# A change to a kernel

A Trainium2 kernel in Tile. Each change is traced through the code before it is run; then its result is given, and at the end why.

## The inputs

From the reference program:

~~~python
kernel_name = 'mk_flamingo_gated_d4_seqx_r4_4b5ea9'
~~~

The reference program's inputs, by name, type and shape:

~~~text
x: float32 [4, 512, 256]
ctx_1024: float32 [4, 64, 256]
mask_BxS_ff1: float32 [4, 512]
mask_BxS2_ik0: int32 [4, 64]
g_xattn: float32 [4]
g_ffn: float32 [4]
L0_xattn_Wf: float32 [256, 256]
L0_xattn_Wh: float32 [256, 256]
L0_xattn_b_att: float32 [256]
L0_xattn_v: float32 [256]
L0_xattn_W_ih0: float32 [1024, 512]
L0_xattn_W_hh0: float32 [1024, 256]
L0_xattn_b_ih0: float32 [1024]
L0_xattn_b_hh0: float32 [1024]
L0_xattn_W_ih1: float32 [1024, 256]
L0_xattn_W_hh1: float32 [1024, 256]
L0_xattn_b_ih1: float32 [1024]
L0_xattn_b_hh1: float32 [1024]
L0_ffn_w1: float32 [8, 256, 1024]
L0_ffn_b1: float32 [8, 1024]
L0_ffn_w2: float32 [8, 1024, 256]
L0_ffn_b2: float32 [8, 256]
L0_ffn_wr: float32 [256, 8]
L0_ffn_br: float32 [8]
L1_xattn_Wq_c: float32 [256, 256]
L1_xattn_bq_c: float32 [256]
L1_xattn_Wk_s: float32 [256, 256]
L1_xattn_bk_s: float32 [256]
L1_xattn_Wv_s: float32 [256, 256]
L1_xattn_bv_s: float32 [256]
L1_xattn_Wq_s: float32 [256, 256]
L1_xattn_bq_s: float32 [256]
L1_xattn_Wk_c: float32 [256, 256]
L1_xattn_bk_c: float32 [256]
L1_xattn_Wv_c: float32 [256, 256]
L1_xattn_bv_c: float32 [256]
L1_xattn_Wg: float32 [256, 512]
L1_xattn_bg: float32 [256]
L1_ffn_router_w: float32 [256, 8]
L1_ffn_w1: float32 [8, 256, 512]
L1_ffn_w3: float32 [8, 256, 512]
L1_ffn_w2: float32 [8, 512, 256]
L2_xattn_Ws: float32 [256, 256]
L2_xattn_W: float32 [256, 256]
L2_xattn_w: float32 [256, 1]
L2_xattn_b: float32 [1, 256]
L2_xattn_Wcw: float32 [1, 256]
L2_xattn_bcw: float32 [1]
L2_xattn_Wcb: float32 [1, 256]
L2_xattn_bcb: float32 [1]
L2_ffn_Wr: float32 [256, 8]
L2_ffn_br: float32 [8]
L2_ffn_W1: float32 [8, 256, 1024]
L2_ffn_b1: float32 [8, 1024]
L2_ffn_W2: float32 [8, 1024, 256]
L2_ffn_b2: float32 [8, 256]
L3_xattn_Wq: float32 [1024, 256]
L3_xattn_Wk: float32 [1024, 256]
L3_xattn_Wv: float32 [1024, 256]
L3_xattn_Wo: float32 [256, 1024]
L3_xattn_bo: float32 [256]
L3_ffn_rhs: float32 [256, 256]
~~~

## The kernel

This version passes the check below. Parts that the changes do not touch are left out, as marked.

~~~python
from collections import deque
from contextlib import ExitStack
import numpy as np
import concourse.bass as bass
import concourse.tile as tile
from concourse import bass_isa, mybir
from concourse._compat import with_exitstack
from concourse.bass import ds, ts
from concourse.masks import make_identity
FP = mybir.dt.float32
BF = mybir.dt.bfloat16
I32 = mybir.dt.int32
AF = mybir.ActivationFunctionType
ALU = mybir.AluOpType
AX = mybir.AxisListType
PSUM = bass.MemoryType.PSUM
P = 128
NB, S, D = 4, 512, 256
SC = 64
NT = NB * S
NJ = NT // P
TPB = S // P
TB = 64
NBLK = S // TB
KD = D // P
NE = 8
SLOT_A, SLOT_B, SLOT_C = 1, 2, 2
ROUND = 1.5 * 2.0**23
F_MOE = (1024, 512, 1024)
class Net:
    def __init__(self, ctx, tc, a):
        self.tc, self.nc, self.a = tc, tc.nc, a
        nc = self.nc
        keep = ctx.enter_context(tc.tile_pool(name="keep", bufs=1))
        self.keep = keep
        self.xtok = keep.tile([P, NJ, D], FP, name="xtok")
        xv = a["x"].rearrange("(j p) d -> p j d", p=P)
        for b in range(NB):
            nc.sync.dma_start(self.xtok[:, ts(b, TPB), :], xv[:, ts(b, TPB), :])
        self.ident = keep.tile([P, P], FP, name="ident")
        make_identity(nc, self.ident)
        self.eps = keep.tile([P, 1], FP, name="eps")
        nc.vector.memset(self.eps, 1e-5)
        graw = keep.tile([P, 2, 4], FP, name="graw")
        nc.sync.dma_start(graw[:, 0, :], a["g_xattn"].partition_broadcast(P))
        nc.sync.dma_start(graw[:, 1, :], a["g_ffn"].partition_broadcast(P))
        self.gate = keep.tile([P, 2, 4], FP, name="gate")
        nc.scalar.activation(self.gate, graw, AF.Tanh)
        self.before = keep.tile([P, NE, NE], FP, name="before")
        nc.gpsimd.memset(self.before, 1.0)
        nc.gpsimd.affine_select(
# ... lines 52 to 64 stand in the diff
        with self.tc.tile_pool(name="ctxp", bufs=1) as pool, self.tc.tile_pool(
            name="ctxps", bufs=2, space=PSUM
        ) as psp:
            c = pool.tile([P, 2, D], FP, name="c")
            nc.sync.dma_start(c, self.a["ctx"].rearrange("(h p) d -> p h d", p=P))
            for k in range(KD):
                ps = psp.tile([P, 2, P], FP, name="ps")
                for h in range(2):
                    nc.tensor.transpose(ps[:, h, :], c[:, h, ts(k, P)], self.ident)
                nc.vector.tensor_copy(self.ctxT[:, k, :], ps.rearrange("p h s -> p (h s)"))
    def fetch(self, part=None):
        nc, a = self.nc, self.a
        for part in (part,) if part else ("up", "down"):
            if not self.coming[part]:
                continue
            layer, e = self.coming[part].popleft()
            if part == "down":
                w = self.weights.tile([P, F_MOE[layer] // P, D], FP, name=f"down_{layer}_{e}", tag="down")
# ... lines 83 to 95 stand in the diff
        assert got[:2] == (layer, e)
        return got[2]
def mm(nc, out, pairs):
    pairs = list(pairs)
    for i, (l, r) in enumerate(pairs):
        nc.tensor.matmul(out, lhsT=l, rhs=r, start=i == 0, stop=i == len(pairs) - 1)
def bc(ap, axis, n):
    ap = ap.unsqueeze(axis)
    shape = list(ap.shape)
    shape[axis] = n
    return ap.to_broadcast(shape)
class Later:
# ... lines 108 to 111 left out
    def __init__(self, net):
        self.net = net
        self.queues = {e: {k: deque() for k in self.KINDS} for e in self.ENGINES}
        self.step = self.place = 0
        self.lag = True
        self.taken = {k: deque(maxlen=n) for k, n in self.BUFFERS.items()}
        self.table = None
    def add(self, engine, fn, after=(), cost=1.0, kind="bulk", takes=(), frees=()):
# ... lines 120 to 127 left out
    def ready(self, task):
# ... lines 129 to 135 left out
        for t in needs:
            if t["at"] is None:
                return False
            step, place = t["at"]
# ... lines 140 to 144 left out
    def fill(self, engine, budget):
# ... lines 146 to 171 left out
def lstm(net):
    tc, nc, a = net.tc, net.nc, net.a
    with ExitStack() as st:
        big = st.enter_context(tc.tile_pool(name="l_big", bufs=1))
# ... lines 176 to 180 left out
        w["w1"] = w1 = big.tile([P, 2, 8, P], FP, name="w1")
        w["b1"] = b1 = big.tile([P, 8], FP, name="b1")
# ... lines 183 to 188 left out
        w["gate"] = big.tile([P, 1], FP, name="hgate")
        w["spare"] = big.tile([P, 2], FP, name="spare")
        with tc.tile_pool(name="l_set", bufs=1) as pool, tc.tile_pool(
            name="l_setps", bufs=2, space=PSUM
        ) as psp:
# ... lines 194 to 198 left out
            ones = pool.tile([P, P], FP, name="ones")
# ... lines 200 to 219 left out
            nc.gpsimd.affine_select(
                out=own, in_=own, compare_op=ALU.is_ge, fill=0.0, base=0,
                pattern=[[128, 2], [-64, NB]], channel_multiplier=1,
            )
            nc.gpsimd.affine_select(
                out=own, in_=own, compare_op=ALU.is_ge, fill=0.0, base=63,
                pattern=[[-128, 2], [64, NB]], channel_multiplier=-1,
# ... lines 227 to 243 left out
            nc.gpsimd.tensor_scalar_mul(w["gate"], net.gate[:, 0, 0:1], 0.5)
            for c in range(2):
                ps = psp.tile([P, 512], FP, name="ps")
# ... lines 247 to 253 left out
                    ps = psp.tile([P, 256], FP, name="ps")
# ... lines 255 to 264 left out
        ctx = dict(
            one=st.enter_context(tc.tile_pool(name="l_one", bufs=1)),
            two=st.enter_context(tc.tile_pool(name="l_two", bufs=2)),
            step=st.enter_context(tc.tile_pool(name="l_step", bufs=2)),
            ps=st.enter_context(tc.tile_pool(name="l_ps", bufs=1, space=PSUM)),
            up=st.enter_context(tc.tile_pool(name="l_up", bufs=2, space=PSUM)),
            down=st.enter_context(tc.tile_pool(name="l_down", bufs=2, space=PSUM)),
        )
        recurrence(net, w, ctx)
def recurrence(net, w, pools):
    nc = net.nc
    one, two, psp = pools["one"], pools["two"], pools["ps"]
    later = Later(net)
    moe0 = load_moe0(net, one)
    ps = {
        "a": psp.tile([P, 64], FP, name="psa"),
        "f": psp.tile([P, 256], FP, name="psf"),
        "r": [psp.tile([P, SC], FP, name=f"psr{p}") for p in range(2)],
    }
# ... lines 284 to 313 left out
    dst = xb[i] = pools["two"].tile([P, KD, NB, P], FP, name="xb")
# ... lines 315 to 319 left out
            box["xn"] = pools["two"].tile([P, D], FP, name="xn")
# ... lines 321 to 324 left out
        def turn(box=box):
            box["ps"] = pools["up"].tile([P, KD, P], FP, name="ps_xt", tag="up")
            for k in range(KD):
                yield nc.tensor.transpose(box["ps"][:, k, :], box["xn"][:, ts(k, P)], net.ident)
# ... lines 329 to 343 left out
                        box["ps"] = pools["up"].tile([P, 2, 256], FP, name="ps_ge", tag="up")
# ... lines 345 to 356 left out
                ge[n] = pools["two"].tile([P, 1024], FP, name="ge")
# ... lines 358 to 362 left out
    sel = net.ident.rearrange("p (b t) -> p b t", b=NB)[:, :, t % 32]
# ... lines 364 to 375 left out
    m["b1"] = pool.tile([P, NE, 8], FP, name="m0_b1")
    nc.sync.dma_start(m["b1"], a["L0_b1"])
    m["b2"] = pool.tile([NE, D], FP, name="m0_b2")
# ... lines 379 to 382 left out
    one, two, up, down = pools["one"], pools["two"], pools["up"], pools["down"]
    box = {}
    add = later.add
    def chain(*a, **k):
        return later.add(*a, kind="chain", **k)
# ... lines 388 to 402 left out
                        cell["ps"] = up.tile([P, 2, 256], FP, name="ps_c", tag="up")
# ... lines 404 to 444 left out
        def turn(p=p, cell=cell):
            cell["ps"] = up.tile([P, 2, P], FP, name="ps_ht", tag="up")
            for c in range(2):
                yield nc.tensor.transpose(
                    cell["ps"][:, c, :], box["g"][:, c, ts(p, P)], net.ident
                )
# ... lines 451 to 458 left out
                box["st"] = two.tile([P, 2, 6], FP, name="st")
# ... lines 460 to 464 left out
        p1 = chain("DVE", lambda put=put: put(1), [t, loaded], 0.5, frees=[("up", t)])
# ... lines 466 to 476 left out
            cell["xn"] = two.tile([P, D], FP, name="xn")
# ... lines 478 to 481 left out
        def turn(cell=cell):
            cell["ps"] = up.tile([P, KD, P], FP, name="ps_xt", tag="up")
            for k in range(KD):
                yield nc.tensor.transpose(cell["ps"][:, k, :], cell["xn"][:, ts(k, P)], net.ident)
# ... lines 486 to 493 left out
        box["pr"] = up.tile([P, 2, NE], FP, name="ps_route", tag="up")
# ... lines 495 to 501 left out
    def tile(name, *shape):
        box[name] = two.tile([P, *shape], FP, name=f"r_{name}")
        return box[name]
    v, N2 = nc.vector, (2, NE)
    steps = [
        lambda: v.tensor_add(tile("lg", *N2), box["pr"], bc(m["br"], 1, 2)),
        lambda: v.tensor_reduce(tile("mx", 2), box["lg"], AX.X, ALU.max),
        lambda: v.tensor_sub(tile("e", *N2), box["lg"], bc(box["mx"], 2, NE)),
        "exp",
        lambda: v.tensor_tensor(tile("over", *N2, NE), bc(box["e"], 2, NE), bc(box["e"], 3, NE), ALU.is_gt),
        lambda: v.tensor_tensor(tile("same", *N2, NE), bc(box["e"], 2, NE), bc(box["e"], 3, NE), ALU.is_equal),
        lambda: v.tensor_mul(box["same"], box["same"], bc(net.before, 1, 2)),
        lambda: v.tensor_add(box["over"], box["over"], box["same"]),
        lambda: v.tensor_reduce(tile("rank", *N2), box["over"], AX.X, ALU.add),
        lambda: v.scalar_tensor_tensor(tile("two", *N2), box["rank"], 1.5, box["e"], ALU.is_lt, ALU.mult),
        lambda: v.tensor_reduce(tile("den", 2), box["two"], AX.X, ALU.add),
        lambda: v.reciprocal(box["den"], box["den"]),
        lambda: v.scalar_tensor_tensor(box["two"], box["rank"], 0.5, box["e"], ALU.is_lt, ALU.mult),
        lambda: v.tensor_mul(tile("comb", *N2), box["two"], bc(box["den"], 2, NE)),
        lambda: v.tensor_scalar_mul(box["comb"], box["comb"], net.gate[:, 1, 0:1]),
# ... lines 522 to 527 left out
    def turn():
        box["pc"] = up.tile([NE, 2, P], FP, name="ps_ct", tag="up")
        for p in range(2):
            yield nc.tensor.transpose(box["pc"][:, p, :], box["comb"][:, p, :], net.ident)
# ... lines 532 to 534 left out
    comb = last
# ... lines 536 to 540 left out
            cell["ps"] = down.tile([P, D], FP, name="ps_b2", tag="down")
# ... lines 542 to 546 left out
            yield nc.vector.tensor_add(xj, xj, cell["ps"])
# ... lines 548 to 557 left out
                    cell["ps"] = up.tile([P, 2, 256], FP, name="ps_up", tag="up")
# ... lines 559 to 576 left out
    def second(e, ex):
        gs = []
        for p in range(2):
            cell = {}
            def part(f, p=p, cell=cell):
                if "down" not in ex:
                    ex["down"] = net.take("down", 0, e)
                if not cell:
                    cell["ps"] = down.tile([P, D], FP, name="ps_down", tag="down")
                yield nc.tensor.matmul(
                    cell["ps"], lhsT=ex["h"][:, f, ts(p, P)], rhs=ex["down"][:, f, :],
                    start=f == 0, stop=f == 7,
                )
            def put(p=p, cell=cell):
                xj = box["xh"][:, p, :]
                yield nc.vector.scalar_tensor_tensor(
                    xj, cell["ps"], box["comb"][:, p, e : e + 1], xj, ALU.mult, ALU.add
                )
            gs.append(([lambda f=f, part=part: part(f) for f in range(8)], put))
        return gs
# ... lines 597 to 620 left out
        for part, e, task in (
            ("up", ph, last_u if ph < NE else None), ("down", ph - 1, last_d if ph else None)
        ):
# ... lines 624 to 717 left out
def weave(main, side, ratio):
    due = 0.0
    for _ in main:
        due += ratio
        while due >= 1:
            due -= 1
            next(side, None)
    for _ in side:
        pass
def run(pieces):
    for _ in pieces:
        pass
def chain(*gens):
    for g in gens:
        yield from g
class InOrder:
    def __init__(self, tc, engine):
        self.tc, self.engine = tc, engine
# ... lines 736 to 738 left out
class Ordered:
    def __init__(self, tc):
        self.nc, self.tensor = tc.nc, InOrder(tc, tc.nc.tensor)
    def __getattr__(self, name):
        return getattr(self.nc, name)
class Tail:
    def __init__(self, net, ctx):
        tc = net.tc
        self.net, self.nc = net, Ordered(tc)
        self.norm_pool = ctx.enter_context(tc.tile_pool(name="t_norm", bufs=2))
        self.moe_pool = ctx.enter_context(tc.tile_pool(name="t_moe", bufs=2))
        self.up = ctx.enter_context(tc.tile_pool(name="t_up", bufs=3, space=PSUM))
        self.down = ctx.enter_context(tc.tile_pool(name="t_down", bufs=2, space=PSUM))
        self.side = ctx.enter_context(tc.tile_pool(name="t_side", bufs=2, space=PSUM))
        self.acc = ctx.enter_context(tc.tile_pool(name="t_acc", bufs=1, space=PSUM))
    def ps(self, *shape):
        return self.side.tile(list(shape), FP, name="ps_side", tag="side")
def norm(t, b, out, turned=True):
    net, pool = t.net, t.norm_pool
    nc = t.nc
    stats = pool.tile([P, TPB, 6], FP, name="ln_stats")
    mv = pool.tile([P, TPB, 2], FP, name="ln_mv")
    for i in range(TPB):
        nc.vector.bn_stats(stats[:, i, :], net.xtok[:, b * TPB + i, :])
        nc.vector.bn_aggr(mv[:, i, :], stats[:, i, :])
    rstd = pool.tile([P, TPB], FP, name="ln_rstd")
    nc.scalar.activation(rstd, mv[:, :, 1], AF.Sqrt, bias=net.eps)
    nc.vector.reciprocal(rstd, rstd)
    yield
    xn = out["xn"] = pool.tile([P, TPB, D], FP, name="xn")
    for i in range(TPB):
        nc.vector.tensor_scalar(
            xn[:, i, :], net.xtok[:, b * TPB + i, :], mv[:, i, 0:1], rstd[:, i : i + 1],
            ALU.subtract, ALU.mult,
# ... lines 773 to 779 stand in the diff
                nc.tensor.transpose(ps[:, i, :], xn[:, i, ts(k, P)], net.ident)
            src = ps.rearrange("p i t -> p (i t)")
            if k:
                nc.scalar.copy(xT[:, k, :], src)
            else:
                nc.vector.tensor_copy(xT[:, k, :], src)
            yield
def load_router(net, layer, pool):
    nc, a = net.nc, net.a
    m = {"wr": pool.tile([P, KD, NE], FP, name=f"wr{layer}")}
    nc.sync.dma_start(m["wr"], a[f"L{layer}_wr"])
    if layer == 2:
        for n, shape in (("br", [P, NE]), ("b1", [P, NE, F_MOE[2] // P]), ("b2", [NE, D])):
            m[n] = pool.tile(shape, FP, name=f"m2_{n}")
# ... lines 794 to 800 stand in the diff
    for i in range(TPB):
        mm(nc, ps[:, i, :], ((xT[:, k, ts(i, P)], m["wr"][:, k, :]) for k in range(KD)))
    lg = pool.tile([P, TPB, NE], FP, name="lg")
    if layer == 1:
        nc.vector.tensor_copy(lg, ps)
    else:
        nc.vector.tensor_add(lg, ps, bc(m["br"], 1, TPB))
# ... lines 808 to 891 stand in the diff
            j = b * TPB + i
            ps = t.down.tile([P, D], FP, name="ps_down", tag="down")
            mm(nc, ps, ((h[:, f, ts(i, P)], down[:, f, :]) for f in range(nfc)))
            nc.vector.scalar_tensor_tensor(
                net.xtok[:, j, :], ps, got["comb"][:, i, e : e + 1], net.xtok[:, j, :],
                ALU.mult, ALU.add,
# ... lines 898 to 903 stand in the diff
    for n in ("wqc", "wks", "wvs", "wqs", "wkc", "wvc"):
        w[n] = pool.tile([P, KD, D], FP, name=f"l1_{n}")
        nc.sync.dma_start(w[n], a[f"L1_{n}"])
    w["wg"] = pool.tile([P, 2 * KD, D], FP, name="l1_wg")
# ... lines 908 to 910 left out
    w["interp"] = pool.tile([SC, S], FP, name="l1_interp")
# ... lines 912 to 914 left out
def context_l1(t, w, pool):
    net = t.net
# ... lines 917 to 926 left out
    for b in range(NB):
        ps = t.ps(SC, D)
        mm(nc, ps, ((net.ctxT[:, k, ts(b, SC)], w["wvs"][:, k, :]) for k in range(KD)))
        nc.vector.tensor_copy(w["vs"][:, b, :], ps)
def both_ways(t, w, pool, b):
    net = t.net
    nc = t.nc
    def b_of(n, oc):
        return w["b"][:, BIAS[n], oc : oc + 1]
# ... lines 936 to 942 stand in the diff
            ps = t.ps(P, S)
            mm(nc, ps, ((w[f"w{n}"][:, k, ts(oc, P)], xs[k]) for k in range(KD)))
            nc.scalar.activation(dst[:, oc, :], ps, AF.Identity, bias=b_of(n, oc))
            yield
    vc = pool.tile([P, TPB, D], FP, name="vc")
    for h in range(2):
        ps = t.ps(P, 2, D)
# ... lines 950 to 955 left out
    ps = t.ps(P, TPB, SC)
# ... lines 957 to 960 left out
    m1 = pool.tile([P, TPB], FP, name="m1")
# ... lines 962 to 964 left out
    nc.scalar.activation(a1, a1, AF.Exp, scale=1.0 / 16)
    yield
    ps = t.ps(SC, S)
    mm(nc, ps, ((w["qsT"][:, oc, ts(b, SC)], kcT[:, oc, :]) for oc in range(2)))
    m2 = pool.tile([SC, 3], FP, name="m2")
# ... lines 970 to 972 left out
    nc.scalar.activation(a2, ps, AF.Exp, bias=m2[:, 0:1], scale=1.0 / 16, accum_out=m2[:, 1:2])
# ... lines 974 to 992 left out
    ps = t.ps(SC, D)
# ... lines 994 to 997 left out
    mix = pool.tile([P, 4, S], FP, name="mix")
    for oc in range(2):
        ps = t.ps(P, S)
        mm(nc, ps, [(w["vs"][:, b, ts(oc, P)], a1T)])
        nc.scalar.activation(mix[:, oc, :], ps, AF.Identity, bias=b_of("vs", oc))
        ps = t.ps(P, S)
# ... lines 1004 to 1010 stand in the diff
        nc.scalar.activation(out[:, oc, :], ps, AF.Tanh, bias=w["hbg"][:, oc : oc + 1], scale=0.5)
        yield
    for oc in range(2):
        nc.vector.tensor_sub(mix[:, oc, :], mix[:, oc, :], mix[:, 2 + oc, :])
        nc.vector.scalar_tensor_tensor(
            out[:, oc, :], out[:, oc, :], 1.0, mix[:, oc, :], ALU.add, ALU.mult
# ... lines 1017 to 1021 left out
    for h in range(2):
        ps = t.ps(P, 2, 2, P)
        for i in range(2):
            for oc in range(2):
                nc.tensor.transpose(ps[:, i, oc, :], out[:, oc, ts(2 * h + i, P)], net.ident)
        xj = net.xtok[:, b * TPB + 2 * h : b * TPB + 2 * h + 2, :].rearrange("p i d -> p (i d)")
        nc.vector.scalar_tensor_tensor(
            xj, ps.rearrange("p i o t -> p (i o t)"), net.gate[:, 0, 1:2], xj, ALU.mult, ALU.add
        )
        yield
def load_l2(net, pool):
    nc, a = net.nc, net.a
    w = {}
    for n in ("ws", "w"):
        w[n] = pool.tile([P, KD, D], FP, name=f"l2_{n}")
        nc.sync.dma_start(w[n], a[f"L2_{n}"])
    w["vec"] = pool.tile([P, 4, KD], FP, name="l2_vec")
    nc.sync.dma_start(w["vec"], a["L2_vec"])
    w["bc"] = pool.tile([P, 2], FP, name="l2_bc")
    nc.sync.dma_start(w["bc"][:, 0:1], a["L2_bcw"].partition_broadcast(P))
    nc.sync.dma_start(w["bc"][:, 1:2], a["L2_bcb"].partition_broadcast(P))
    w["mask"] = pool.tile([P, NB * SC], I32, name="l2_mask")
    nc.sync.dma_start(w["mask"], a["mask"].partition_broadcast(P))
    return w
def context_l2(t, w, pool):
    net = t.net
    nc = t.nc
    w["wslide"] = pool.tile([P, KD, 63], FP, name="wslide")
    nc.vector.memset(w["wslide"], 0.0)
    nc.vector.tensor_copy(w["wslide"][:, :, 31], w["vec"][:, 0, :])
    w["txtT"] = pool.tile([P, KD, NB * SC], FP, name="txtT")
    for ec in range(KD):
        ps = t.ps(P, NB * SC)
        mm(nc, ps, ((w["ws"][:, k, ts(ec, P)], net.ctxT[:, k, :]) for k in range(KD)))
        nc.vector.tensor_scalar_add(w["txtT"][:, ec, :], ps, w["vec"][:, 1, ec : ec + 1])
        yield
    w["cw"] = pool.tile([P, 2, NB * SC], FP, name="cw")
    rep = pool.tile([P, 2, KD, P], FP, name="rep")
    for m in range(2):
        nc.vector.tensor_copy(rep[:, m], bc(w["vec"][:, 2 + m, :], 2, P))
        ps = t.ps(P, NB * SC)
        mm(nc, ps, ((rep[:, m, k, :], net.ctxT[:, k, :]) for k in range(KD)))
        nc.vector.tensor_copy(w["cw"][:, m, :], ps)
        yield
    w["off"] = pool.tile([P, NB, SC], FP, name="off")
    offv = w["off"].rearrange("p b s -> p (b s)")
    nc.vector.tensor_copy(offv, w["mask"])
    nc.vector.tensor_scalar(offv, offv, -1.0, 1.0, ALU.mult, ALU.add)
    nc.vector.tensor_scalar_mul(offv, offv, -1e30)
    yield
def additive(t, w, pool, b):
    net = t.net
    nc = t.nc
    got = {}
# ... lines 1076 to 1078 left out
        ps = t.ps(P, S)
# ... lines 1080 to 1084 left out
    before = None
    for i, ec in [*groups, (None, None)]:
        hs = []
        for q in range(4) if i is not None else ():
            col = b * SC + 16 * q + i
# ... lines 1090 to 1096 left out
        if before:
            j, fc, old = before
            for q in range(4):
                nc.tensor.matmul(
                    psr[ts(q, 32), :], lhsT=w["wslide"][:, fc, 31 - j : 63 - j], rhs=old[q],
                    start=j == 0 and fc == 0, stop=j == 15 and fc == KD - 1,
                )
        before = (i, ec, hs)
        yield
    rt = pool.tile([P, S], FP, name="rt")
    nc.vector.tensor_copy(rt, psr)
    yield
    ps = t.ps(P, TPB, P)
    for i in range(TPB):
        nc.tensor.transpose(ps[:, i, :], rt[:, ts(i, P)], net.ident)
    rho = pool.tile([P, TPB, SC], FP, name="rho")
    for i in range(TPB):
# ... lines 1114 to 1119 left out
    mx = pool.tile([P, TPB], FP, name="mx")
# ... lines 1121 to 1129 left out
        nc.vector.tensor_mul(prod, rho, bc(w["cw"][:, m, ts(b, SC)], 1, TPB))
# ... lines 1131 to 1137 left out
    for i in range(TPB):
        nc.scalar.activation(
            y[:, i, :], got["xn"][:, i, :], AF.Identity, bias=wb[:, 1, i : i + 1],
            scale=wb[:, 0, i : i + 1],
# ... lines 1142 to 1147 left out
NP = 8
def load_l3(net, pool):
# ... lines 1150 to 1153 left out
    w["wk"], w["wv"] = wkv[:, 0], wkv[:, 1]
    for n in ("wk", "wv", "wq"):
        nc.sync.dma_start(w[n], a[f"L3_{n}"])
    w["wo"] = pool.tile([P, NP, D], FP, name="l3_wo")
    nc.sync.dma_start(w["wo"], a["L3_wo"])
    w["bo"] = pool.tile([1, D], FP, name="l3_bo")
    nc.sync.dma_start(w["bo"], a["L3_bo"])
    w["rhs"] = pool.tile([P, KD, D], FP, name="l3_rhs")
    nc.sync.dma_start(w["rhs"], a["L3_rhs"])
    return w
def context_l3(t, w, pool):
    net = t.net
    nc = t.nc
    w["ones"] = pool.tile([1, P], FP, name="ones")
    nc.vector.memset(w["ones"], 1.0)
    w["kT"] = pool.tile([P, NP, NB * SC], FP, name="kT")
    w["v"] = pool.tile([P, NB, NP, 64], FP, name="v")
    for pr in range(NP):
        ps = t.ps(P, NB * SC)
# ... lines 1173 to 1175 left out
    for b in range(NB):
        ps = t.ps(P, 512)
        for par in range(2):
            mm(nc, ps[ts(par, 64), :], (
                (net.ctxT[:, k, ts(b, SC)], w["wv"][:, k, ts(par, 512)]) for k in range(KD)
            ))
        nc.scalar.copy(w["v"][:, b].rearrange("p n d -> p (n d)"), ps)
        yield
    w["identb"] = pool.tile([P, P], BF, name="identb")
    nc.vector.tensor_copy(w["identb"], net.ident)
    ab = pool.tile([P, KD, D], FP, name="ab")
    rsc = w["rsc"] = pool.tile([P, D], FP, name="rsc")
    for k in range(KD):
        nc.vector.scalar_tensor_tensor(
            ab[:, k, :], w["rhs"][:, k, :], -1.0, w["rhs"][:, k, :], ALU.mult, ALU.max
        )
    nc.vector.tensor_max(ab[:, 0, :], ab[:, 0, :], ab[:, 1, :])
    nc.gpsimd.partition_all_reduce(rsc, ab[:, 0, :], P, bass_isa.ReduceOp.max)
    yield
    nc.vector.tensor_scalar(rsc, rsc, 1e-12, 1.0 / 127.0, ALU.max, ALU.mult)
    rinv = pool.tile([P, D], FP, name="rinv")
    nc.vector.reciprocal(rinv, rsc)
# ... lines 1198 to 1203 left out
def heads(t, w, pool, b):
    net = t.net
    nc = t.nc
    got = {}
    yield from norm(t, b, got)
    qT = pool.tile([P, NP, S], FP, name="qT", tag="qo")
    for pr in range(NP):
        ps = t.ps(P, S)
        mm(nc, ps, ((w["wq"][:, k, ts(pr, P)], got["xT"][:, k, :]) for k in range(KD)))
        nc.scalar.copy(qT[:, pr, :], ps)
        yield
    atT = pool.tile([P, NP, S], FP, name="atT", tag="atT")
    for i in range(TPB):
        at = pool.tile([P, NP, 2, SC], FP, name="at", bufs=2)
        ev = at.rearrange("p n o s -> p o n s")
        m = pool.tile([P, 2, NP], FP, name="m", bufs=2)
        for par in range(2):
            ps = t.ps(P, NP, SC)
            r = ts(par, 64)
            for pr in range(NP):
                mm(nc, ps[:, pr, :], [(qT[r, pr, ts(i, P)], w["kT"][r, pr, ts(b, SC)])])
            nc.vector.tensor_reduce(m[:, par, :], ps, AX.X, ALU.max)
            nc.vector.tensor_sub(ev[:, par], ps, bc(m[:, par, :], 2, SC))
            yield
        nc.scalar.activation(at, at, AF.Exp, scale=0.125)
# ... lines 1229 to 1242 left out
    for pr in range(NP):
        ps = t.ps(P, S)
# ... lines 1245 to 1252 left out
    for i in range(TPB):
        ps = t.ps(P, D)
# ... lines 1255 to 1257 left out
        xj = net.xtok[:, b * TPB + i, :]
        nc.vector.scalar_tensor_tensor(xj, ps, net.gate[:, 0, 3:4], xj, ALU.mult, ALU.add)
        yield
def quantised(t, w, pool, b, out):
    net = t.net
    nc = t.nc
    got = {}
    yield from norm(t, b, got, turned=False)
    xn = got["xn"]
    lsc = pool.tile([P, TPB], FP, name="lsc")
    linv = pool.tile([P, TPB], FP, name="linv")
    nc.vector.tensor_reduce(lsc, xn, AX.X, ALU.max, apply_absolute_value=True)
    nc.vector.tensor_scalar(lsc, lsc, 1e-12, 1.0 / 127.0, ALU.max, ALU.mult)
    nc.vector.reciprocal(linv, lsc)
    yield
# ... lines 1273 to 1282 stand in the diff
            nc.tensor.transpose(pt[:, k, :], ql[:, ts(k, P)], w["identb"])
        qT = pool.tile([P, KD, P], BF, name="qqT", bufs=3)
        nc.scalar.copy(qT, pt)
        ps = t.ps(P, D)
        mm(nc, ps, ((qT[:, k, :], w["qr"][:, k, :]) for k in range(KD)))
        nc.vector.scalar_tensor_tensor(y, ps, lsc[:, i : i + 1], w["rsc"], ALU.mult, ALU.mult)
        nc.vector.scalar_tensor_tensor(
            y, y, net.gate[:, 1, 3:4], net.xtok[:, j, :], ALU.mult, ALU.add
# ... lines 1291 to 1294 left out
def gated_blocks_kernel(ctx: ExitStack, tc: tile.TileContext, a, out):
    net = Net(ctx, tc, a)
    net.context()
    lstm(net)
# ... lines 1299 to 1328 stand in the diff
    k, n = m.shape[-2:]
    m = m.reshape(*m.shape[:-2], k // P, P, n)
    return np.ascontiguousarray(np.swapaxes(m, -3, -2))
def _col(v):
    return np.ascontiguousarray(np.asarray(v).reshape(2, P).T)
# ... lines 1334 to 1336 left out
def _interpolation():
    pos = (np.arange(S, dtype=np.float32) + np.float32(0.5)) * np.float32(SC / S) - np.float32(0.5)
    pos = np.clip(pos, 0.0, SC - 1).astype(np.float32)
# ... lines 1340 to 1372 left out
    for layer, (w1, b1, w2, b2, wr, br) in {
        0: ("w1", "b1", "w2", "b2", "wr", "br"),
        2: ("W1", "b1", "W2", "b2", "Wr", "br"),
    }.items():
# ... lines 1377 to 1415 left out
~~~

## The check

Each version is built for the chip and then run in the instruction-level simulator with its race detector on. The run must end, and the outputs must be finite and agree with the reference within bounds. A version can fail by a data race, a semaphore race, a deadlock, NaN or inf, wrong values, a read of memory that it has not written, or a refusal by the build. The simulator fills memory that was never written with NaN and refuses most reads of bytes that still belong to an earlier tile. Tile gives a tile its slot at its first write; tiles of one tag take their slots in the order in which the code first writes them, while other ready work may be reordered; a deadlock over slots is found when the kernel is built.

## Change 1, to the kernel above

~~~diff
--- before.py
+++ after.py
@@ -52,13 +52,13 @@
             out=self.before, in_=self.before, compare_op=ALU.is_gt, fill=0.0, base=0,
             pattern=[[1, NE], [-1, NE]], channel_multiplier=0,
         )
-        self.weights = ctx.enter_context(tc.tile_pool(name="weights", bufs=2))
+        self.weights = ctx.enter_context(tc.tile_pool(name="weights", bufs=3))
         self.ready = {part: deque() for part in ("up", "down")}
-        order = [
-            (layer, e) for layer in range(3) for _ in range(NBLK if layer == 0 else NB)
-            for e in range(NE)
-        ]
-        self.coming = {part: deque(order) for part in ("up", "down")}
+        self.coming = {part: deque() for part in ("up", "down")}
+        self.expect(0, NBLK)
+    def expect(self, layer, times):
+        for part in self.coming.values():
+            part.extend((layer, e) for _ in range(times) for e in range(NE))
     def context(self):
         nc = self.nc
         self.ctxT = self.keep.tile([P, KD, NB * SC], FP, name="ctxT")
@@ -83,13 +83,8 @@
                 nc.sync.dma_start(w, a[f"L{layer}_w2"][e])
             else:
                 w = self.weights.tile([P, 2048], FP, name=f"up_{layer}_{e}", tag="up")
-                if layer == 1:
-                    w = w.rearrange("p (w k f) -> p w k f", w=2, k=KD)
-                    nc.sync.dma_start(w[:, 0], a["L1_w1"][e])
-                    nc.sync.dma_start(w[:, 1], a["L1_w3"][e])
-                else:
-                    w = w.rearrange("p (k f) -> p k f", k=KD)
-                    nc.sync.dma_start(w, a[f"L{layer}_w1"][e])
+                w = w.rearrange("p (k f) -> p k f", k=KD)
+                nc.sync.dma_start(w, a[f"L{layer}_w1"][e])
             self.ready[part].append((layer, e, w))
     def take(self, part, layer, e):
         got = self.ready[part].popleft()
@@ -773,7 +768,7 @@
         )
     yield
     if turned:
-        xT = out["xT"] = pool.tile([P, KD, S], FP, name="xT", bufs=3)
+        xT = out["xT"] = pool.tile([P, KD, S], FP, name="xT")
         for k in range(KD):
             ps = t.ps(P, TPB, P)
             for i in range(TPB):
@@ -794,7 +789,7 @@
             src = a[f"L2_{n}"]
             nc.sync.dma_start(m[n], src.partition_broadcast(P) if n == "br" else src)
     return m
-def route(t, layer, m, xT, out):
+def ranked(t, layer, m, xT, rank, key):
     net, pool = t.net, t.moe_pool
     nc = t.nc
     ps = t.ps(P, TPB, NE)
@@ -808,84 +803,66 @@
     yield
     mx = pool.tile([P, TPB], FP, name="mx")
     nc.vector.tensor_reduce(mx, lg, AX.X, ALU.max)
-    pr = pool.tile([P, TPB, NE], FP, name="pr")
-    nc.vector.tensor_sub(pr, lg, bc(mx, 2, NE))
-    nc.scalar.activation(pr, pr, AF.Exp)
-    yield
-    den = pool.tile([P, TPB], FP, name="den")
+    nc.vector.tensor_sub(key, lg, bc(mx, 2, NE))
+    nc.scalar.activation(key, key, AF.Exp)
+    yield
     if layer == 2:
-        nc.vector.tensor_reduce(den, pr, AX.X, ALU.add)
+        den = pool.tile([P, TPB], FP, name="den")
+        nc.vector.tensor_reduce(den, key, AX.X, ALU.add)
         nc.vector.reciprocal(den, den)
-        nc.vector.tensor_mul(pr, pr, bc(den, 2, NE))
-    key = lg if layer == 1 else pr
-    over = pool.tile([P, TPB, NE, NE], FP, name="over")
-    same = pool.tile([P, TPB, NE, NE], FP, name="same")
-    nc.vector.tensor_tensor(over, bc(key, 2, NE), bc(key, 3, NE), ALU.is_gt)
-    nc.vector.tensor_tensor(same, bc(key, 2, NE), bc(key, 3, NE), ALU.is_equal)
+        nc.vector.tensor_mul(key, key, bc(den, 2, NE))
+    by = lg if layer == 1 else key
+    over = pool.tile([P, TPB, NE, NE], FP, name="over", bufs=1)
+    same = pool.tile([P, TPB, NE, NE], FP, name="same", bufs=1)
+    nc.vector.tensor_tensor(over, bc(by, 2, NE), bc(by, 3, NE), ALU.is_gt)
+    nc.vector.tensor_tensor(same, bc(by, 2, NE), bc(by, 3, NE), ALU.is_equal)
     nc.vector.tensor_mul(same, same, bc(net.before, 1, TPB))
     nc.vector.tensor_add(over, over, same)
-    rank = pool.tile([P, TPB, NE], FP, name="rank")
     nc.vector.tensor_reduce(rank, over, AX.X, ALU.add)
-    yield
-    comb = out["comb"] = pool.tile([P, TPB, NE], FP, name="comb")
-    if layer == 2:
-        nc.vector.tensor_mul(over, over, bc(pr, 2, NE))
-        nc.vector.tensor_reduce(comb, over, AX.X, ALU.add)
-        nc.vector.tensor_add(comb, comb, pr)
-        nc.vector.tensor_single_scalar(comb, comb, 0.8, ALU.is_lt)
-        nc.vector.tensor_single_scalar(rank, rank, 0.5, ALU.is_lt)
-        nc.vector.tensor_max(comb, comb, rank)
-        nc.vector.tensor_mul(comb, comb, pr)
-    else:
-        two = pool.tile([P, TPB, NE], FP, name="two")
-        nc.vector.scalar_tensor_tensor(two, rank, 1.5, pr, ALU.is_lt, ALU.mult)
-        nc.vector.tensor_reduce(den, two, AX.X, ALU.add)
-        nc.vector.reciprocal(den, den)
-        nc.vector.tensor_mul(comb, two, bc(den, 2, NE))
-    if layer == 1:
-        nc.vector.tensor_scalar(comb, comb, net.gate[:, 1, 1:2], 0.5, ALU.mult, ALU.mult)
-    else:
-        nc.vector.tensor_scalar_mul(comb, comb, net.gate[:, 1, layer : layer + 1])
-    yield
-def ready_moe(t, layer, m, b, out):
+    yield over
+def ready_moe(t, m, b, out):
     net, pool = t.net, t.moe_pool
     nc = t.nc
     yield from norm(t, b, out)
-    yield from route(t, layer, m, out["xT"], out)
-    if layer == 2:
-        ps = t.ps(NE, TPB, P)
-        for i in range(TPB):
-            nc.tensor.transpose(ps[:, i, :], out["comb"][:, i, :], net.ident)
-        combT = pool.tile([NE, S], FP, name="combT")
-        nc.scalar.copy(combT, ps.rearrange("p i t -> p (i t)"))
-        yield
-        for h in range(2):
-            ps = t.ps(P, 2, D)
-            for i in range(2):
-                mm(nc, ps[:, i, :], [(combT[:, ts(2 * h + i, P)], m["b2"])])
-            xj = net.xtok[:, b * TPB + 2 * h : b * TPB + 2 * h + 2, :]
-            nc.vector.tensor_add(xj, xj, ps)
-            yield
-def moe(t, layer, m, b, got):
+    pr = pool.tile([P, TPB, NE], FP, name="pr")
+    rank = pool.tile([P, TPB, NE], FP, name="rank")
+    over = None
+    for over in ranked(t, 2, m, out["xT"], rank, pr):
+        yield
+    comb = out["comb"] = pool.tile([P, TPB, NE], FP, name="comb")
+    nc.vector.tensor_mul(over, over, bc(pr, 2, NE))
+    nc.vector.tensor_reduce(comb, over, AX.X, ALU.add)
+    nc.vector.tensor_add(comb, comb, pr)
+    nc.vector.tensor_single_scalar(comb, comb, 0.8, ALU.is_lt)
+    nc.vector.tensor_single_scalar(rank, rank, 0.5, ALU.is_lt)
+    nc.vector.tensor_max(comb, comb, rank)
+    nc.vector.tensor_mul(comb, comb, pr)
+    nc.vector.tensor_scalar_mul(comb, comb, net.gate[:, 1, 2:3])
+    yield
+    ps = t.ps(NE, TPB, P)
+    for i in range(TPB):
+        nc.tensor.transpose(ps[:, i, :], comb[:, i, :], net.ident)
+    combT = pool.tile([NE, S], FP, name="combT", bufs=1)
+    nc.scalar.copy(combT, ps.rearrange("p i t -> p (i t)"))
+    yield
+    for h in range(2):
+        ps = t.ps(P, 2, D)
+        for i in range(2):
+            mm(nc, ps[:, i, :], [(combT[:, ts(2 * h + i, P)], m["b2"])])
+        xj = net.xtok[:, b * TPB + 2 * h : b * TPB + 2 * h + 2, :]
+        nc.vector.tensor_add(xj, xj, ps)
+        yield
+def moe(t, m, b, got):
     net = t.net
     nc = t.nc
-    nfc = F_MOE[layer] // P
-    xs = [got["xT"][:, k, :] for k in range(KD)]
+    nfc = F_MOE[2] // P
     for e in range(NE):
-        up, down = net.take("up", layer, e), net.take("down", layer, e)
-        h = t.moe_pool.tile([P, nfc, S], FP, name=f"h{layer}", tag="h")
+        up, down = net.take("up", 2, e), net.take("down", 2, e)
+        h = t.hidden.tile([P, nfc, S], FP, name="h2")
         for f in range(nfc):
             ps = t.up.tile([P, S], FP, name="ps_up", tag="up")
-            if layer == 1:
-                mm(nc, ps, ((up[:, 0, k, ts(f, P)], xs[k]) for k in range(KD)))
-                pu = t.up.tile([P, S], FP, name="ps_up3", tag="up")
-                mm(nc, pu, ((up[:, 1, k, ts(f, P)], xs[k]) for k in range(KD)))
-                nc.scalar.activation(h[:, f, :], ps, AF.Tanh, scale=0.5)
-                nc.vector.scalar_tensor_tensor(h[:, f, :], h[:, f, :], 1.0, ps, ALU.add, ALU.mult)
-                nc.vector.tensor_mul(h[:, f, :], h[:, f, :], pu)
-            else:
-                mm(nc, ps, ((up[:, k, ts(f, P)], xs[k]) for k in range(KD)))
-                nc.scalar.activation(h[:, f, :], ps, AF.Relu, bias=m["b1"][:, e, f : f + 1])
+            mm(nc, ps, ((up[:, k, ts(f, P)], got["xT"][:, k, :]) for k in range(KD)))
+            nc.scalar.activation(h[:, f, :], ps, AF.Relu, bias=m["b1"][:, e, f : f + 1])
             yield
         net.fetch("up")
         for i in range(TPB):
@@ -898,6 +875,195 @@
             )
             yield
         net.fetch("down")
+GB = 2
+GJ = GB * TPB
+NP1 = 2 * GJ + NE - 1
+class Picks:
+    def __init__(self, t, m, pool):
+        net, nc = t.net, t.nc
+        self.m, self.pool = m, pool
+        self.dram = pool["dram"]
+        one = pool["one"]
+        ones = one.tile([P, P], FP, name="ones")
+        nc.vector.memset(ones, 1.0)
+        self.ones, self.upper = ones, one.tile([P, P], FP, name="upper")
+        nc.gpsimd.memset(self.upper, 1.0)
+        nc.gpsimd.affine_select(
+            out=self.upper, in_=self.upper, compare_op=ALU.is_gt, fill=0.0, base=0,
+            pattern=[[1, P]], channel_multiplier=-1,
+        )
+        ps = t.ps(P, P)
+        mm(nc, ps, [(ones, self.upper)])
+        self.col = one.tile([P, P], FP, name="col")
+        nc.vector.tensor_copy(self.col, ps)
+        ps = t.ps(P, GJ)
+        mm(nc, ps, [(self.upper, ones[:, 0:GJ])])
+        self.tok = one.tile([P, GJ], FP, name="tok")
+        nc.vector.scalar_tensor_tensor(self.tok, self.col[:, 0:GJ], 128.0, ps, ALU.mult, ALU.add)
+def picks(t, pk, g, batches, out):
+    net, pool, nc = t.net, t.moe_pool, t.nc
+    two = pk.pool["two"]
+    rank = two.tile([P, GJ, NE], FP, name="g_rank")
+    key = two.tile([P, GJ, NE], FP, name="g_key")
+    rows = out["rows"] = pk.dram.tile([GB * S, D], FP, name="rows")
+    for n, b in enumerate(batches):
+        got = {}
+        yield from batches[b]()
+        yield from norm(t, b, got)
+        nc.sync.dma_start(rows[ts(n, S), :].rearrange("(i p) d -> p i d", p=P), got["xn"])
+        here = ts(n, TPB)
+        for _ in ranked(t, 1, pk.m, got["xT"], rank[:, here, :], key[:, here, :]):
+            yield
+    v = nc.vector
+    def tile(name, *shape, dt=FP):
+        x = out[name] = two.tile([P, *shape], dt, name=f"g_{name}")
+        return x
+    sel = tile("sel", GJ, NE)
+    v.tensor_single_scalar(sel, rank, 1.5, ALU.is_lt)
+    ps = t.ps(P, 2, GJ, NE)
+    mm(nc, ps[:, 0], [(pk.upper, sel)])
+    mm(nc, ps[:, 1], [(pk.ones, sel)])
+    tot, pos = tile("tot", GJ + 1, NE), tile("pos", GJ, NE)
+    v.memset(tot[:, 0, :], 0.0)
+    v.tensor_copy(tot[:, 1:, :], ps[:, 1])
+    v.tensor_copy(pos, ps[:, 0])
+    yield
+    both, first = tile("both", GJ, NE), tile("first", GJ, NE)
+    den, cw = tile("den", GJ), tile("cw", 2, GJ)
+    v.tensor_mul(both, sel, key)
+    v.tensor_reduce(den, both, AX.X, ALU.add)
+    v.reciprocal(den, den)
+    v.tensor_scalar(den, den, net.gate[:, 1, 1:2], 0.5, ALU.mult, ALU.mult)
+    v.tensor_mul(both, both, bc(den, 2, NE))
+    v.scalar_tensor_tensor(first, rank, 0.5, both, ALU.is_lt, ALU.mult)
+    v.tensor_sub(both, both, first)
+    v.tensor_reduce(cw[:, 0, :], first, AX.X, ALU.add)
+    v.tensor_reduce(cw[:, 1, :], both, AX.X, ALU.add)
+    yield
+    for j in range(1, GJ + 1):
+        v.tensor_add(tot[:, j, :], tot[:, j, :], tot[:, j - 1, :])
+    nb, start, upto = tile("nb", NE), tile("start", NE), tile("upto", NE, NE)
+    v.tensor_scalar(nb, tot[:, GJ, :], 1.0 / 128, 63.5 / 128, ALU.mult, ALU.add)
+    v.tensor_scalar(nb, nb, ROUND, ROUND, ALU.add, ALU.subtract)
+    v.tensor_mul(upto, net.before, bc(nb, 1, NE))
+    v.tensor_reduce(start, upto, AX.X, ALU.add)
+    past, eb = tile("past", NP1, NE - 1), tile("eb", NP1)
+    v.tensor_tensor(past, bc(start[:, 1:], 1, NP1), bc(pk.col[:, 0:NP1], 2, NE - 1), ALU.is_le)
+    v.tensor_reduce(eb, past, AX.X, ALU.add)
+    v.tensor_copy(tile("expert", NP1, dt=I32), eb)
+    yield
+    v.tensor_add(pos, pos, tot[:, 0:GJ, :])
+    v.tensor_scalar_mul(start, start, 128.0)
+    v.tensor_add(pos, pos, bc(start, 1, GJ))
+    v.tensor_mul(pos, pos, sel)
+    v.scalar_tensor_tensor(first, rank, 0.5, pos, ALU.is_lt, ALU.mult)
+    v.tensor_sub(pos, pos, first)
+    place = tile("place", 2, GJ)
+    v.tensor_reduce(place[:, 0, :], first, AX.X, ALU.add)
+    v.tensor_reduce(place[:, 1, :], pos, AX.X, ALU.add)
+    v.tensor_copy(tile("index", 2, GJ, dt=I32), place)
+    blk = tile("blk", 2, GJ)
+    v.tensor_scalar(blk, place, 1.0 / 128, -63.5 / 128, ALU.mult, ALU.add)
+    v.tensor_scalar(blk, blk, ROUND, ROUND, ALU.add, ALU.subtract)
+    v.scalar_tensor_tensor(place, blk, -128.0, place, ALU.mult, ALU.add)
+    yield
+    ps = t.ps(P, NP1)
+    for k in range(2):
+        for j in range(GJ):
+            hot = two.tile([P, P], FP, name="hot")
+            v.tensor_scalar(hot, pk.col, place[:, k, j : j + 1], None, ALU.is_equal)
+            val = two.tile([P, NP1], FP, name="val")
+            v.tensor_scalar(
+                val, pk.col[:, 0:NP1], blk[:, k, j : j + 1], pk.tok[:, j : j + 1],
+                ALU.is_equal, ALU.mult,
+            )
+            nc.tensor.matmul(
+                ps, lhsT=hot, rhs=val, start=k == j == 0, stop=k == 1 and j == GJ - 1
+            )
+            if j % 4 == 3:
+                yield
+    v.tensor_copy(tile("token", NP1, dt=I32), ps)
+    yield
+def picked(t, pk, got):
+    net, nc = t.net, t.nc
+    sp, two = net.nc.sync, pk.pool["two"]
+    three = pk.pool["three"]
+    res = got["res"] = pk.dram.tile([NP1 * P, D], FP, name="res")
+    w, x, h = {}, {}, {}
+    def fetch(i):
+        if i >= NP1:
+            return
+        up = net.weights.tile([P, 2, KD, 512], FP, name="up_1", tag="up")
+        down = net.weights.tile([P, 4, D], FP, name="down_1", tag="down")
+        e = sp.value_load(got["expert"][0:1, i : i + 1], min_val=0, max_val=NE - 1)
+        for dst, n in ((up[:, 0], "w1"), (up[:, 1], "w3"), (down, "w2")):
+            sp.dma_start(dst, net.a[f"L1_{n}"][ds(e, 1)].rearrange("e p k f -> p (e k) f"))
+        w[i] = up, down
+    def gather(i):
+        if i >= NP1:
+            return
+        xg = three.tile([P, D], FP, name="xg")
+        nc.gpsimd.indirect_dma_start(
+            out=xg[:, :], out_offset=None, in_=got["rows"][:, :],
+            in_offset=bass.IndirectOffsetOnAxis(ap=got["token"][:, i : i + 1], axis=0),
+        )
+        x[i] = xg
+    def turn(i):
+        ps = t.ps(P, KD, P)
+        for k in range(KD):
+            nc.tensor.transpose(ps[:, k, :], x[i][:, ts(k, P)], net.ident)
+        xT = x[i] = two.tile([P, KD, P], FP, name="xT_1")
+        nc.vector.tensor_copy(xT, ps)
+    for i in range(3):
+        fetch(i)
+        gather(i)
+    yield
+    turn(0)
+    yield
+    for i in range(NP1 + 2):
+        if i < NP1:
+            up = w[i][0]
+            ps = [t.up.tile([P, 512], FP, name="ps_up", tag="up") for _ in range(2)]
+            for n in range(2):
+                mm(nc, ps[n], ((x[i][:, k, :], up[:, n, k, :]) for k in range(KD)))
+            h[i] = two.tile([P, 512], FP, name="h_1")
+            nc.scalar.activation(h[i], ps[0], AF.Tanh, scale=0.5)
+            nc.vector.scalar_tensor_tensor(h[i], h[i], 1.0, ps[0], ALU.add, ALU.mult)
+            nc.vector.tensor_mul(h[i], h[i], ps[1])
+            yield
+        if i and i <= NP1:
+            ps = t.ps(P, 4, P)
+            for f in range(4):
+                nc.tensor.transpose(ps[:, f, :], h[i - 1][:, ts(f, P)], net.ident)
+            h[i - 1] = two.tile([P, 4, P], FP, name="hT_1")
+            nc.scalar.copy(h[i - 1], ps)
+            yield
+        if i > 1:
+            ps = t.down.tile([P, D], FP, name="ps_down", tag="down")
+            mm(nc, ps, ((h[i - 2][:, f, :], w[i - 2][1][:, f, :]) for f in range(4)))
+            y = two.tile([P, D], FP, name="y_1")
+            nc.vector.tensor_copy(y, ps)
+            nc.sync.dma_start(res[ts(i - 2, P), :], y)
+            yield
+        if i + 1 < NP1:
+            turn(i + 1)
+            yield
+        fetch(i + 3)
+        gather(i + 3)
+def back(t, pk, g, got):
+    net, nc = t.net, t.nc
+    for j in range(GJ):
+        for k in range(2):
+            y = pk.pool["three"].tile([P, D], FP, name="yg")
+            nc.gpsimd.indirect_dma_start(
+                out=y[:, :], out_offset=None, in_=got["res"][:, :],
+                in_offset=bass.IndirectOffsetOnAxis(ap=got["index"][:, k, j : j + 1], axis=0),
+            )
+            xj = net.xtok[:, g * GJ + j, :]
+            nc.vector.scalar_tensor_tensor(
+                xj, y, got["cw"][:, k, j : j + 1], xj, ALU.mult, ALU.add
+            )
+        yield
 def load_l1(net, pool):
     nc, a = net.nc, net.a
     w = {}
@@ -936,7 +1102,7 @@
     got = {}
     yield from norm(t, b, got)
     xs = [got["xT"][:, k, :] for k in range(KD)]
-    qcT = pool.tile([P, 2, S], FP, name="qcT")
+    qcT = pool.tile([P, 2, S], FP, name="qcT", tag="qo")
     kcT = pool.tile([P, 2, S], FP, name="kcT")
     for dst, n in ((qcT, "qc"), (kcT, "kc")):
         for oc in range(2):
@@ -1004,7 +1170,7 @@
         mm(nc, ps, [(s2c[:, ts(oc, P)], w["interp"])])
         nc.vector.tensor_scalar_add(mix[:, 2 + oc, :], ps, b_of("vc", oc))
         yield
-    out = pool.tile([P, 2, S], FP, name="out")
+    out = pool.tile([P, 2, S], FP, name="out", tag="qo")
     for oc in range(2):
         ps = t.ps(P, S)
         mm(nc, ps, ((w["wg"][:, kk, ts(oc, P)], mix[:, kk, :]) for kk in range(4)))
@@ -1273,10 +1439,10 @@
     ov = out.rearrange("(j p) d -> p j d", p=P)
     for i in range(TPB):
         j = b * TPB + i
-        y = pool.tile([P, D], FP, name="yq", bufs=3)
+        y = pool.tile([P, D], FP, name="yq", bufs=2)
         nc.vector.tensor_scalar(y, xn[:, i, :], linv[:, i : i + 1], ROUND, ALU.mult, ALU.add)
         nc.vector.tensor_scalar(y, y, ROUND, 127.0, ALU.subtract, ALU.min)
-        ql = pool.tile([P, D], BF, name="ql", bufs=3)
+        ql = pool.tile([P, D], BF, name="ql", bufs=2)
         nc.vector.tensor_scalar_max(ql, y, -127.0)
         pt = t.side.tile([P, KD, P], BF, name="pt", tag="side")
         for k in range(KD):
@@ -1299,30 +1465,48 @@
     t = Tail(net, ctx)
     mp = ctx.enter_context(tc.tile_pool(name="routers", bufs=1))
     got = [{} for _ in range(NB)]
-    got2 = [{} for _ in range(NB)]
+    pairs = [{} for _ in range(2)]
     def second(b):
-        return ready_moe(t, 2, m2, b, got2[b])
-    with tc.tile_pool(name="attn2", bufs=1) as p2:
+        return ready_moe(t, m2, b, got[b])
+    with tc.tile_pool(name="attn2", bufs=1, side="right") as p2, ExitStack() as st:
+        pool = {
+            n: st.enter_context(tc.tile_pool(name=f"picks_{n}", bufs=k, side="right"))
+            for n, k in (("one", 1), ("two", 2), ("three", 3))
+        }
+        pool["dram"] = st.enter_context(
+            tc.tile_pool(name="picks_dram", bufs=2, space=bass.MemoryType.DRAM)
+        )
         with tc.tile_pool(name="attn1", bufs=1) as p1:
             w1 = load_l1(net, p1)
             m1, m2 = load_router(net, 1, mp), load_router(net, 2, mp)
             w2 = load_l2(net, p2)
             context_l1(t, w1, p1)
-            def layer1(b):
-                return chain(both_ways(t, w1, p1, b), ready_moe(t, 1, m1, b, got[b]))
+            pk = Picks(t, m1, pool)
+            def layer1(g):
+                return picks(t, pk, g, {
+                    b: lambda b=b: both_ways(t, w1, p1, b) for b in (2 * g, 2 * g + 1)
+                }, pairs[g])
             run(layer1(0))
-            weave(moe(t, 1, m1, 0, got[0]), chain(layer1(1), context_l2(t, w2, p2)), 0.7)
-            weave(moe(t, 1, m1, 1, got[1]), chain(layer1(2), additive(t, w2, p2, 0)), 1.9)
-            weave(moe(t, 1, m1, 2, got[2]), chain(layer1(3), additive(t, w2, p2, 1)), 1.9)
-        weave(moe(t, 1, m1, 3, got[3]), chain(additive(t, w2, p2, 2), second(0)), 1.55)
-        weave(moe(t, 2, m2, 0, got2[0]), chain(additive(t, w2, p2, 3), second(1)), 1.05)
+            weave(picked(t, pk, pairs[0]), chain(layer1(1), context_l2(t, w2, p2)), 1.0)
+        t.hidden = ctx.enter_context(tc.tile_pool(name="t_hidden", bufs=2))
+        weave(
+            picked(t, pk, pairs[1]),
+            chain(back(t, pk, 0, pairs[0]), additive(t, w2, p2, 0), second(0), additive(t, w2, p2, 1)), 2.5,
+        )
+        net.expect(2, NB)
+        for _ in range(3):
+            net.fetch()
+        weave(moe(t, m2, 0, got[0]), chain(back(t, pk, 1, pairs[1]), additive(t, w2, p2, 2), second(1)), 1.0)
+        weave(moe(t, m2, 1, got[1]), chain(additive(t, w2, p2, 3), second(2)), 1.0)
     p3 = ctx.enter_context(tc.tile_pool(name="attn3", bufs=1))
     w3 = load_l3(net, p3)
     def layer3(b):
         return chain(heads(t, w3, p3, b), quantised(t, w3, p3, b, out))
-    weave(moe(t, 2, m2, 1, got2[1]), chain(second(2), context_l3(t, w3, p3), layer3(0)), 0.9)
-    weave(moe(t, 2, m2, 2, got2[2]), chain(second(3), layer3(1)), 0.75)
-    weave(moe(t, 2, m2, 3, got2[3]), layer3(2), 0.6)
+    weave(
+        moe(t, m2, 2, got[2]),
+        chain(second(3), context_l3(t, w3, p3), layer3(0), layer3(1)), 1.2,
+    )
+    weave(moe(t, m2, 3, got[3]), layer3(2), 0.6)
     run(layer3(3))
 def _rows(m):
     m = np.asarray(m)
~~~

### Trace

1. Hunks in order.
- `weights` goes from bufs=2 to bufs=3; `coming` starts with layer 0 only, and `expect` adds more.
- `fetch` loses its layer-1 branch.
- In `norm`, `xT` loses `bufs=3` and takes the `t_norm` pool's bufs=2.
- `route` becomes `ranked`, writing into a passed `rank` and `key`; `over` and `same` get bufs=1.
- `ready_moe` and `moe` become layer-2 only; `h2` comes from `t.hidden`.
- New: `Picks`, `picks`, `picked`, `back`, with DRAM tiles `rows` and `res`, gathers, and register-indexed weight loads.
- `qcT` and `out` share tag `qo`; `yq` and `ql` go to bufs=2.
- The driver has a new weave order, with pools on the right side.

2. Weights. Are any layer-1 entries still expected from `fetch`? `expect(0, NBLK)` queues 8*8 layer-0 entries; when they run out, `if not self.coming[part]: continue` skips. `picked` makes its own tiles under tags `up` and `down`, 2048 and 1024 floats, within the 2048-float slots. Layer 2 comes from `net.expect(2, NB)` and three `net.fetch()` calls after `picked` has been traced, so three slots are enough. `take` then finds (2, e) in order.

3. Picks constants. `upper[p, i]` is 1 for i > p. `col = ones.T @ upper` gives i in every row, and `tok = 128*j + p` matches the row order `(i p)` of `rows`. NP1 = 16 + 7 = 23; 2048 picks over 8 experts need at most 23 blocks of 128. Ceil: n=0 gives 0.496 -> 0, n=1 gives 0.504 -> 1, n=128 gives 1.496 -> 1, n=129 gives 1.504 -> 2. Floor for `blk`: place 127 -> 0.496 -> 0, 128 -> 0.504 -> 1. Values agree.

4. Positions. `tot[0]=0` and `tot[j+1]` holds column j's count; after the loop `tot[j]` is the count before column j and `tot[GJ]` the total. `start` is multiplied by 128 only after `past` has read it. `index` is copied before `place` is reduced modulo 128. `eb` lies in 0..7. Empty places get token 0, a legal row. `res` is written for all 23 blocks before `back` gathers with index at most 2943. Both DRAM tiles are pool tiles, so their accesses are tracked.

5. Does `down` in `picked` starve? At the end of trip 0, `fetch(3)` wants the slot of `down` 0, which is read in trip 2 (`w[i - 2][1]`). Trips 1 and 2 read `up` 1 and 2 and `down` 0, all loaded already. The load of `down` 3 is simply late; the `y` stores on the same queue may be scheduled ahead of it, and nothing in trips 1 or 2 needs the weights of block 3. Trip 10 is alike with blocks 10 to 13; in trips 23 and 24, `fetch` returns at once. No cycle.

6. Token accumulation in `picks`. `ps = t.ps(P, NP1)` stays open over four yields while `picked` takes other `side` tiles. The tag has two slots; one is held and the other recycles, since slots come from a free pool. The open group owns its bank, and the Trainium skill's PSUM page confines a first matmul's clearing to its own bank. This closes.

7. `xT` with two slots. Which `xT` tiles live together? `second(b)` puts one in `got[b]["xT"]`, and it lives until `moe(t, m2, b, got[b])` has read it for e = 7. Every `both_ways`, `additive` and `heads` also makes one through `norm` with `turned=True`.
- `picked(pairs[1])` weave: additive 0 finishes, second(0) takes a slot and keeps it, additive 1 takes the other. Two.
- moe 0 weave: got[0] is held; additive 2 uses the other and frees it; second(1) takes it. Two.
- moe 1 weave: got[1] is held, got[0] is free; additive 3, then second(2). Two.
- moe 2 weave: got[2] is held by the running `moe`; `second(3)` takes the other and keeps it for moe 3. Then `layer3(0)` runs `heads`, whose `yield from norm(t, b, got)` makes a third.

8. When does the third come due? `moe` yields 8 + 4 times per expert, 96 in all. At ratio 1.2 that is about 115 side steps. `second(3)` takes about 11 (norm 4, ranked 3, comb 1, combT 1, b2 2), and `context_l3` roughly 15 to 20. So the norm of `heads(0)` is traced around main step 25, in expert 2, with five experts of `moe` 2 still to read `got["xT"][:, k, :]`.

9. Can the third write ever happen? Its first write is `nc.vector.tensor_copy(xT[:, k, :], src)` for k = 0. It needs a slot from got[2] or got[3].
- got[3] is freed only by moe 3, traced after this weave.
- got[2] is freed by the up matmuls of expert 7 in moe 2.
Those matmuls go through `t.nc`, an `Ordered`, whose `tensor` is `InOrder(tc, tc.nc.tensor)`. Its body is left out; the names say that tensor instructions keep the written order. In that order the `heads` matmuls `mm(nc, ps, ((w["wq"][:, k, ts(pr, P)], got["xT"][:, k, :]) ...))` come before expert 7's. The cycle: the xT copy waits for a slot, the slot waits for expert 7's matmuls, these wait behind the q matmuls, and those wait for the xT copy.

10. Could reordering rescue it? Vector and scalar work may move, but the cycle needs only TensorE's order plus the slot. If `InOrder` did not constrain the matmuls, `moe` 2 could run ahead and the layout would merely be slow; that body is not printed. The former `bufs=3` fitted exactly this need: in the old moe 2 weave, got2[2], got2[3] and the heads tile were live at once.

11. Other places, briefly. `qcT` and `out` on tag `qo` with one slot: `qcT` serves the scores, whose results precede `out`; its full reader list is partly unseen. `over` with bufs=1 is consumed by `comb` just after `ranked` ends, before another `ranked` is traced by the same side chain. `combT` with bufs=1 is read at once by the b2 matmuls. `t.hidden` is set before the first `moe`. Space with the right-side pools cannot be totalled from the printed lines.

12. Weighing. The picking arithmetic and DRAM hand-offs hold. The fault that depends on no data is the third live `xT` in a two-slot tag during the moe 2 weave, with in-order TensorE work between the waiter and the releaser. The forecast is a slot deadlock found when the kernel is built; a space refusal is the lesser possibility.

Verdict before the run: it deadlocks (chance of passing: 9 in 100).

### Result

The version deadlocked.

~~~text
DeadlockException: Deadlock detected!
Tile up_2_5_51920 (needed by I-51921, InstDMACopy from kernel.py::87) is waiting for a slot of tag 'up' of pool 'weights' (bufs=3); all of that tag's slots are held by up_2_2_51431, up_2_3_51602, up_2_4_51747.
Tile xT_51825 (needed by I-51831, InstTensorCopy from kernel.py::780) is waiting for a slot of tag 'xT' (without tag= or offset=, a tile's tag is its name) of pool 't_norm' (bufs=2); all of that tag's slots are held by xT_51289, xT_51525.
Tile down_2_5_52003 (needed by I-52004, InstDMACopy from kernel.py::83) is waiting for a slot of tag 'down' of pool 'weights' (bufs=3); all of that tag's slots are held by down_2_2_51473, down_2_3_51668, down_2_4_51832.
If the tiles on a line above must be live at the same time, raise bufs= for their tag or give some of them another tag.
  line 1596, in kernel: with _tile.TileContext(nc) as tc:
~~~

## Trying a fix

Steps 7 and 9 found it: `xT_51825` is the tile of `heads(0)`; `xT_51289` and `xT_51525` are those of `second(2)` and `second(3)`. The waits of `up_2_5_51920` and `down_2_5_52003` follow from it. `second(3)` must run after both `heads`, which adds no memory.

~~~diff
--- before.py
+++ after.py
@@ -1505,5 +1505,5 @@
     weave(
         moe(t, m2, 2, got[2]),
-        chain(second(3), context_l3(t, w3, p3), layer3(0), layer3(1)), 1.2,
+        chain(context_l3(t, w3, p3), layer3(0), layer3(1), second(3)), 1.2,
     )
     weave(moe(t, m2, 3, got[3]), layer3(2), 0.6)
~~~

During `moe` 2 one `xT` slot belongs to `got[2]`; the other passes from `heads(0)` to `heads(1)` to `second(3)`, each releasing it through earlier TensorE work. `weave` drains its side, so `got[3]` is complete before `moe` 3, and `layer3(2)` then has one slot free. Batch 3 is independent of batches 0 and 1, and no space is added. What remains is a later fault that the deadlock hid, such as a race or wrong values in the new picking code. Chance of passing: 79 in 100.

The patched version passed the check.

The run confirms that moving `second(3)` last cures the slot cycle with every `bufs` count unchanged; the patched version was not run on a chip. It gives up preparing batch 3 ahead of `layer3(0)` and `layer3(1)` in that weave. The account of how `heads` releases its slot rests partly on left-out lines of `heads` and on the left-out body of `InOrder`. "`second(3)` must run after both `heads`" is too strong: another place to mend is the `xT` line in `norm`, where a third slot would hold the third tile, once 4096 bytes per partition are freed for it.

## Why change 1 failed

The deciding rule, from the message, is that tiles of one tag that must be live together need as many slots. A wait for a slot becomes a cycle when no held tile can be released without the waiter. Here the releasing matmuls stand, in TensorE's written order, behind the q matmuls that read the waiting tile.

Before the change, `bufs=3` on `xT` protected these lines: it covered the tile that `moe` reads, the one kept for the next `moe`, and the one that `heads` makes.

On a chip. The build stops while the instructions are being ordered, so no program exists and nothing reaches a chip.

The trace in hindsight. Steps 7 to 9 decided it, and the cause is the reported one.

Step 8 is slightly off: "in expert 2, with five experts of `moe` 2 still to read". `xT_51825` is numbered before `down_2_4_51832`, which `moe` fetches when expert 1 ends, so the tile likely came in expert 1's last part, with experts 2 to 7, six, still ahead. Main step 24 gives 28 side steps (24 × 1.2 = 28.8). Less 11 for `second(3)` and 3 for `norm`, at most 14 remain, so "roughly 15 to 20" for `context_l3` is too high. That count rested on left-out lines.

Steps 9 and 10 guessed `InOrder`'s body; the deadlock supports the guess. Step 11's doubt about space is settled by the patched version, which builds with the same pools and the same `bufs`.

To carry over. When a change cuts a tag's `bufs` or reorders woven generators, count for each weave the tiles of that tag still to be read, including one kept for a later stage, and check whether the releaser waits for the waiter, for example because work that needs the waiting tile precedes the releaser in an in-order engine's written order.
